# A change to a kernel

A Trainium2 kernel in Tile. Each change is traced through the code before it is run; then its result is given, and at the end why.

## The inputs

From the reference program:

~~~python
kernel_name = 'mk_seq_postln_d1_jaxref_r8_f17f9a'
_drawn_inputs = setup_inputs
def setup_inputs(seed: int=0):
    np.random.seed(seed)
    _w = jnp.asarray
    def _L0_attn_setup():
        import jax, jax.numpy as jnp
        import numpy as np
        H, KV, HD, HID = (32, 8, 128, 512)
        THETA, FACTOR, HI_FF, LO_FF, ORIG_MAX = (500000.0, 8.0, 4.0, 1.0, 1024)
        def _llama3_inv_freq():
            inv = 1.0 / THETA ** (np.arange(0, HD, 2, dtype=np.float64) / HD)
            wavelen = 2.0 * np.pi / inv
            low_wl = ORIG_MAX / LO_FF
            high_wl = ORIG_MAX / HI_FF
            smooth = (ORIG_MAX / wavelen - LO_FF) / (HI_FF - LO_FF)
            scaled = np.where(wavelen > low_wl, inv / FACTOR, inv)
            mid = (wavelen <= low_wl) & (wavelen >= high_wl)
            scaled = np.where(mid, (1 - smooth) * inv / FACTOR + smooth * inv, scaled)
            return scaled.astype(np.float32)
        def _rope_cos_sin(T):
            inv = _llama3_inv_freq()
            pos = np.arange(T, dtype=np.float32)
            freqs = pos[:, None] * inv[None, :]
            emb = np.concatenate([freqs, freqs], axis=-1)
            return (jnp.asarray(np.cos(emb)), jnp.asarray(np.sin(emb)))
        def _rotate_half(x):
            x1, x2 = jnp.split(x, 2, axis=-1)
            return jnp.concatenate([-x2, x1], axis=-1)
        key = jax.random.key(seed)
        ks = jax.random.split(key, 5)
        s = 1.0 / np.sqrt(HID)
        return {'x': jax.random.normal(ks[0], (1, 256, HID), jnp.float32), 'wq': jax.random.normal(ks[1], (HID, H * HD), jnp.float32) * s, 'wk': jax.random.normal(ks[2], (HID, KV * HD), jnp.float32) * s, 'wv': jax.random.normal(ks[3], (HID, KV * HD), jnp.float32) * s, 'wo': jax.random.normal(ks[4], (H * HD, HID), jnp.float32) * s}
    _L0_attn_in = _L0_attn_setup()
    def _L0_ffn_setup():
        import jax, jax.numpy as jnp
        import numpy as np
        RMS_EPS = 1e-05
        key = jax.random.key(seed)
        k1, k2, k3, k4 = jax.random.split(key, 4)
        B, S, H, I = (1, 256, 512, 1792)
        x = jax.random.normal(k1, (B, S, H), dtype=jnp.float32)
        ln_w = jnp.ones((H,), dtype=jnp.float32)
        gate_w = jax.random.normal(k2, (I, H), dtype=jnp.float32) * 0.02
        up_w = jax.random.normal(k3, (I, H), dtype=jnp.float32) * 0.02
        down_w = jax.random.normal(k4, (H, I), dtype=jnp.float32) * 0.02
        return {'x': x, 'ln_w': ln_w, 'gate_w': gate_w, 'up_w': up_w, 'down_w': down_w}
    _L0_ffn_in = _L0_ffn_setup()
    _d = {'L0_attn_x': _L0_attn_in['x'], 'L0_attn_wq': _L0_attn_in['wq'], 'L0_attn_wk': _L0_attn_in['wk'], 'L0_attn_wv': _L0_attn_in['wv'], 'L0_attn_wo': _L0_attn_in['wo'], 'L0_ffn_ln_w': _L0_ffn_in['ln_w'], 'L0_ffn_gate_w': _L0_ffn_in['gate_w'], 'L0_ffn_up_w': _L0_ffn_in['up_w'], 'L0_ffn_down_w': _L0_ffn_in['down_w']}
    _x0 = _d['L0_attn_x']
    _d['L0_attn_x'] = jax.random.normal(jax.random.fold_in(jax.random.key(seed), 1), (1, 1024, 512), dtype=_x0.dtype)
    del _x0
    return _d
def setup_inputs(seed=0):
    import zlib
    import numpy as np
    out = dict(_drawn_inputs(seed))
    spreads = {'L0_ffn_ln_w': (1.0, 0.2)}
    factors = {}
    for name, (base, spread) in spreads.items():
        noise = np.random.default_rng([zlib.crc32(name.encode()), seed]).standard_normal(out[name].shape)
        drawn = base * np.exp(spread * noise) if base else spread * noise
        out[name] = jnp.asarray(drawn.astype(out[name].dtype))
    for name, factor in factors.items():
        out[name] = (out[name] * factor).astype(out[name].dtype)
    return out
~~~

## The kernel

This version passes the check below.

~~~python
import math
from contextlib import ExitStack
import concourse.bass as bass
import concourse.tile as tile
from concourse import mybir
from concourse._compat import with_exitstack
from concourse.masks import make_causal_mask, make_identity
F32 = mybir.dt.float32
AF = mybir.ActivationFunctionType
ALU = mybir.AluOpType
AX = mybir.AxisListType
PSUM = bass.MemoryType.PSUM
P = 128
T = 1024
HID = 512
HEADS = 32
KV = 8
HD = 128
REP = HEADS // KV
INNER = 1792
NT = T // P
NC = HID // P
NI = INNER // P
W = 512
EPS = 1e-5
MASKED = -3.0e38
@with_exitstack
def kernel_body(
    ctx: ExitStack,
    tc: tile.TileContext,
    x: bass.AP,
    wq: bass.AP,
    wk: bass.AP,
    wv: bass.AP,
    wo: bass.AP,
    ln_w: bass.AP,
    gate_t: bass.AP,
    up_t: bass.AP,
    down_t: bass.AP,
    rope_cos: bass.AP,
    rope_sin: bass.AP,
    out: bass.AP,
):
    nc = tc.nc
    scale = 1.0 / math.sqrt(HD)
    const = ctx.enter_context(tc.tile_pool(name="const", bufs=1))
    keep = ctx.enter_context(tc.tile_pool(name="keep", bufs=1))
    wp = ctx.enter_context(tc.tile_pool(name="wp", bufs=5))
    small = ctx.enter_context(tc.tile_pool(name="small", bufs=8))
    ps_s = ctx.enter_context(tc.tile_pool(name="ps_s", bufs=2, space=PSUM))
    ps_t = ctx.enter_context(tc.tile_pool(name="ps_t", bufs=2, space=PSUM))
    ps_m = ctx.enter_context(tc.tile_pool(name="ps_m", bufs=2, space=PSUM))
    def pair(name):
        return ps_s.tile([P, 2 * W], F32, tag="pair", name=name)
    def tbank(name):
        return ps_t.tile([P, 4, P], F32, tag="tbank", name=name)
    def mbank(name):
        return ps_m.tile([P, W], F32, tag="mbank", name=name)
    def stat(tag, name):
        return small.tile([P, 1], F32, tag=tag, name=name)
    def weight(name, src):
        rows, cols = src.shape
        t = wp.tile([P, 4, W], F32, tag="w", name=name)
        nc.sync.dma_start(
            t[:, : rows // P, :cols], src.rearrange("(c p) f -> p c f", p=P)
        )
        return t
    res = [keep.tile([P, HID], F32, tag=f"res{i}", name=f"res{i}") for i in range(NT)]
    for i in range(NT):
        nc.sync.dma_start(res[i], x[i * P : (i + 1) * P, :])
    ident = const.tile([P, P], F32, tag="ident", name="ident")
    make_identity(nc, ident)
    mask = const.tile([P, P], F32, tag="mask", name="mask")
    make_causal_mask(nc, mask, mask_val=MASKED)
    eps = const.tile([P, 1], F32, tag="eps", name="eps")
    nc.gpsimd.memset(eps, EPS)
    lnw = const.tile([P, NC], F32, tag="lnw", name="lnw")
    with ExitStack() as att:
        ap = att.enter_context(tc.tile_pool(name="ap", bufs=1))
        kp = att.enter_context(tc.tile_pool(name="kp", bufs=2))
        qp = att.enter_context(tc.tile_pool(name="qp", bufs=REP + 1))
        pp = att.enter_context(tc.tile_pool(name="pp", bufs=2 * REP))
        tp = att.enter_context(tc.tile_pool(name="tp", bufs=3))
        op = att.enter_context(tc.tile_pool(name="op", bufs=2))
        cos = ap.tile([P, T], F32, tag="cos", name="cos")
        sin = ap.tile([P, T], F32, tag="sin", name="sin")
        xT = ap.tile([P, NC, T], F32, tag="xT", name="xT")
        v = ap.tile([P, NT, KV * HD], F32, tag="v", name="v")
        def group_weights(g):
            wk_g = kp.tile([P, NC, HD], F32, tag="wk", name=f"wk{g}")
            nc.sync.dma_start(
                wk_g,
                wk[:, g * HD : (g + 1) * HD].rearrange("(c p) f -> p c f", p=P),
            )
            cols = slice(g * REP * HD, (g + 1) * REP * HD)
            return wk_g, weight(f"wq{g}", wq[:, cols]), weight(f"wo{g}", wo[cols, :])
        wv_h = [weight("wv0", wv[:, :W])]
        loaded = group_weights(0)
        nc.sync.dma_start(cos, rope_cos)
        nc.sync.dma_start(sin, rope_sin)
        wv_h.append(weight("wv1", wv[:, W:]))
        nc.sync.dma_start(lnw, ln_w.rearrange("(c p) -> p c", p=P))
        for i in range(NT):
            pt = tbank(f"xt_ps{i}")
            for c in range(NC):
                nc.tensor.transpose(pt[:, c, :], res[i][:, c * P : (c + 1) * P], ident)
            nc.vector.tensor_copy(xT[:, :, i * P : (i + 1) * P], pt)
        for h in range(2):
            for j in range(NT):
                pv = mbank(f"v_ps{h}_{j}")
                for c in range(NC):
                    nc.tensor.matmul(
                        pv,
                        lhsT=xT[:, c, j * P : (j + 1) * P],
                        rhs=wv_h[h][:, c, :],
                        start=(c == 0),
                        stop=(c == NC - 1),
                    )
                nc.scalar.copy(v[:, j, h * W : (h + 1) * W], pv)
        def project(dst, w, cols, name):
            for h in range(T // W):
                ts = slice(h * W, (h + 1) * W)
                ps = mbank(f"{name}_ps{h}")
                for c in range(NC):
                    nc.tensor.matmul(
                        ps,
                        lhsT=w[:, c, cols],
                        rhs=xT[:, c, ts],
                        start=(c == 0),
                        stop=(c == NC - 1),
                    )
                a = op.tile([P, W], F32, tag="rope_a", name=f"{name}_a{h}")
                b = op.tile([P, W], F32, tag="rope_b", name=f"{name}_b{h}")
                nc.vector.tensor_tensor(a, ps, cos[:, ts], ALU.mult)
                nc.vector.tensor_tensor(b[:64, :], ps[64:, :], sin[64:, ts], ALU.mult)
                nc.vector.tensor_tensor(b[64:, :], ps[:64, :], sin[:64, ts], ALU.mult)
                nc.gpsimd.tensor_tensor(dst[:, ts], a, b, ALU.add)
        def scores(g, i, h, qT, kT):
            n = (i + 1) * P
            u = f"{g}_{i}_{h}"
            s = pair(f"s{u}")
            for k0 in range(0, n, W):
                k1 = min(n, k0 + W)
                nc.tensor.matmul(
                    s[:, k0:k1],
                    lhsT=qT[:, i * P : (i + 1) * P],
                    rhs=kT[:, k0:k1],
                    start=True,
                    stop=True,
                )
            nc.vector.tensor_tensor(s[:, i * P : n], s[:, i * P : n], mask, ALU.add)
            nmax = stat("nmax", f"nmax{u}")
            nc.vector.tensor_reduce(nmax, s[:, :n], AX.X, ALU.max, negate=True)
            p = pp.tile([P, T], F32, tag="p", name=f"p{u}")
            total = stat("total", f"total{u}")
            nc.scalar.activation(p[:, :n], s[:, :n], AF.Exp, bias=nmax, accum_out=total)
            share = stat("share", f"share{u}")
            nc.vector.reciprocal(share, total)
            nc.gpsimd.tensor_scalar(
                p[:, :n], p[:, :n], share, 1.0, ALU.mult, ALU.mult
            )
            return p
        def values_steps(g, i, probs):
            u = f"{g}_{i}"
            pTs = {}
            o = mbank(f"o{u}")
            oT = op.tile([P, REP, P], F32, tag="oT", name=f"oT{u}")
            def turn(j):
                pt = tbank(f"pt{u}_{j}")
                for h in range(REP):
                    nc.tensor.transpose(
                        pt[:, h, :], probs[h][:, j * P : (j + 1) * P], ident
                    )
                pTs[j] = tp.tile([P, REP, P], F32, tag="pT", name=f"pT{u}_{j}")
                nc.scalar.copy(pTs[j], pt)
            def weigh(j):
                nc.tensor.matmul(
                    o,
                    lhsT=v[:, j, g * HD : (g + 1) * HD],
                    rhs=pTs.pop(j).rearrange("p h q -> p (h q)"),
                    start=(j == 0),
                    stop=(j == i),
                )
                if j == i:
                    nc.vector.tensor_copy(oT.rearrange("p h q -> p (h q)"), o)
            steps = [lambda: turn(0)]
            for j in range(1, i + 1):
                steps.append(lambda j=j: turn(j))
                steps.append(lambda j=j: weigh(j - 1))
            steps.append(lambda: weigh(i))
            return steps, oT
        def project_out(g, i, oT, wo_g):
            y = mbank(f"y{g}_{i}")
            for h in range(REP):
                nc.tensor.matmul(
                    y,
                    lhsT=oT[:, h, :],
                    rhs=wo_g[:, h, :],
                    start=(h == 0),
                    stop=(h == REP - 1),
                )
            nc.vector.tensor_tensor(res[i], y, res[i], ALU.add)
        steps, after, ready = [], None, None
        for g in range(KV):
            wk_g, wq_g, wo_g = loaded
            nc.gpsimd.tensor_scalar(wk_g, wk_g, scale, 1.0, ALU.mult, ALU.mult)
            kT = kp.tile([P, T], F32, tag="kT", name=f"kT{g}")
            project(kT, wk_g, slice(0, HD), f"k{g}")
            qTs = []
            for h in range(REP):
                qTs.append(qp.tile([P, T], F32, tag="qT", name=f"qT{g}_{h}"))
                project(qTs[h], wq_g, slice(h * HD, (h + 1) * HD), f"q{g}_{h}")
            if g + 1 < KV:
                loaded = group_weights(g + 1)
            for i in range(NT):
                probs = []
                for h in range(REP):
                    probs.append(scores(g, i, h, qTs[h], kT))
                    if h == 0 and ready is not None:
                        project_out(*ready)
                        ready = None
                    for step in steps[
                        h * len(steps) // REP : (h + 1) * len(steps) // REP
                    ]:
                        step()
                ready = after
                steps, oT = values_steps(g, i, probs)
                after = (g, i, oT, wo_g)
        if ready is not None:
            project_out(*ready)
        for step in steps:
            step()
        project_out(*after)
    with ExitStack() as ffn:
        fp = ffn.enter_context(tc.tile_pool(name="fp", bufs=1))
        gp = ffn.enter_context(tc.tile_pool(name="gp", bufs=3))
        nT = fp.tile([P, NC, T], F32, tag="nT", name="nT")
        hT = fp.tile([P, NI, T], F32, tag="hT", name="hT")
        def statistics(i, name):
            parts = small.tile([P, 6], F32, tag="bn", name=f"{name}_bn{i}")
            nc.vector.bn_stats(parts, res[i])
            mv = small.tile([P, 2], F32, tag="mv", name=f"{name}_mv{i}")
            nc.vector.bn_aggr(mv, parts)
            return mv
        def rstd(var, factor, name):
            r = stat("rstd", name)
            nc.scalar.activation(r, var, AF.Sqrt, bias=eps, scale=factor)
            nc.vector.reciprocal(r, r)
            return r
        for i in range(NT):
            mv = statistics(i, "ln1")
            r = rstd(mv[:, 1:2], 1.0, f"ln1_r{i}")
            nc.vector.tensor_scalar(
                res[i], res[i], mv[:, 0:1], r, ALU.subtract, ALU.mult
            )
            sq = gp.tile([P, HID], F32, tag="sq", name=f"sq{i}")
            total = stat("total", f"sqsum{i}")
            nc.scalar.activation(sq, res[i], AF.Square, accum_out=total)
            r = rstd(total, 1.0 / HID, f"rms_r{i}")
            n = gp.tile([P, HID], F32, tag="n", name=f"n{i}")
            nc.vector.tensor_scalar(n, res[i], r, None, ALU.mult)
            pt = tbank(f"nt_ps{i}")
            for c in range(NC):
                nc.tensor.transpose(pt[:, c, :], n[:, c * P : (c + 1) * P], ident)
            for c in range(NC):
                nc.vector.tensor_scalar(
                    nT[:, c, i * P : (i + 1) * P],
                    pt[:, c, :],
                    lnw[:, c : c + 1],
                    None,
                    ALU.mult,
                )
        for i0 in range(0, INNER, W):
            i1 = min(INNER, i0 + W)
            wg = weight(f"wg{i0}", gate_t[:, i0:i1])
            wu = weight(f"wu{i0}", up_t[:, i0:i1])
            for m in range(i0 // P, i1 // P):
                cols = slice(m * P - i0, (m + 1) * P - i0)
                for h in range(T // W):
                    ts = slice(h * W, (h + 1) * W)
                    gu = pair(f"gu{m}_{h}")
                    for k, w in enumerate((wg, wu)):
                        for c in range(NC):
                            nc.tensor.matmul(
                                gu[:, k * W : (k + 1) * W],
                                lhsT=w[:, c, cols],
                                rhs=nT[:, c, ts],
                                start=(c == 0),
                                stop=(c == NC - 1),
                            )
                    s = gp.tile([P, W], F32, tag="silu", name=f"silu{m}_{h}")
                    nc.scalar.activation(s, gu[:, :W], AF.Silu)
                    nc.vector.tensor_tensor(hT[:, m, ts], gu[:, W:], s, ALU.mult)
        wd = [
            weight(f"wd{i0}", down_t[i0 : min(INNER, i0 + W), :])
            for i0 in range(0, INNER, W)
        ]
        for i in range(NT):
            y = mbank(f"f{i}")
            for m in range(NI):
                nc.tensor.matmul(
                    y,
                    lhsT=hT[:, m, i * P : (i + 1) * P],
                    rhs=wd[m // 4][:, m % 4, :],
                    start=(m == 0),
                    stop=(m == NI - 1),
                )
            nc.vector.tensor_tensor(res[i], y, res[i], ALU.add)
            mv = statistics(i, "ln2")
            r = rstd(mv[:, 1:2], 1.0, f"ln2_r{i}")
            o = gp.tile([P, HID], F32, tag="o", name=f"o{i}")
            nc.vector.tensor_scalar(o, res[i], mv[:, 0:1], r, ALU.subtract, ALU.mult)
            nc.sync.dma_start(out[i * P : (i + 1) * P, :], o)
def _rope_tables():
    import numpy as np
    theta, factor, hi_ff, lo_ff, orig_max = 500000.0, 8.0, 4.0, 1.0, 1024
    inv = 1.0 / theta ** (np.arange(0, HD, 2, dtype=np.float64) / HD)
    wavelen = 2.0 * np.pi / inv
    low_wl = orig_max / lo_ff
    high_wl = orig_max / hi_ff
    smooth = (orig_max / wavelen - lo_ff) / (hi_ff - lo_ff)
    scaled = np.where(wavelen > low_wl, inv / factor, inv)
    mid = (wavelen <= low_wl) & (wavelen >= high_wl)
    scaled = np.where(mid, (1 - smooth) * inv / factor + smooth * inv, scaled)
    freqs = np.arange(T, dtype=np.float32)[:, None] * scaled.astype(np.float32)[None, :]
    cos, sin = np.cos(freqs).T, np.sin(freqs).T
    return (
        np.ascontiguousarray(np.concatenate([cos, cos])),
        np.ascontiguousarray(np.concatenate([sin, -sin])),
    )
def kernel(**inputs):
    import numpy as np
    from concourse import bacc
    from concourse.bass_utils import run_bass_kernel_spmd
    given = {k: np.asarray(a) for k, a in inputs.items()}
    cos, sin = _rope_tables()
    arrays = {
        "x": given["L0_attn_x"].reshape(T, HID),
        "wq": given["L0_attn_wq"],
        "wk": given["L0_attn_wk"],
        "wv": given["L0_attn_wv"],
        "wo": given["L0_attn_wo"],
        "ln_w": given["L0_ffn_ln_w"],
        "gate_t": given["L0_ffn_gate_w"].T,
        "up_t": given["L0_ffn_up_w"].T,
        "down_t": given["L0_ffn_down_w"].T,
        "rope_cos": cos,
        "rope_sin": sin,
    }
    arrays = {k: np.ascontiguousarray(a) for k, a in arrays.items()}
    nc = bacc.Bacc("TRN2", target_bir_lowering=False, num_devices=1)
    args = [
        nc.dram_tensor(k, a.shape, mybir.dt.from_np(a.dtype), kind="ExternalInput").ap()
        for k, a in arrays.items()
    ]
    out = nc.dram_tensor("out", (T, HID), F32, kind="ExternalOutput").ap()
    with tile.TileContext(nc) as tc:
        kernel_body(tc, *args, out)
    r = run_bass_kernel_spmd(nc, [arrays], core_ids=[0])
    return r.results[0]["out"].reshape(1, T, HID)
~~~

## The check

Each version is built for the chip and then run in the instruction-level simulator with its race detector on. The run must end, and the outputs must be finite and agree with the reference within bounds. A version can fail by a data race, a semaphore race, a deadlock, NaN or inf, wrong values, a read of memory that it has not written, or a refusal by the build. The simulator fills memory that was never written with NaN and refuses most reads of bytes that still belong to an earlier tile. Tile gives a tile its slot at its first write; tiles of one tag take their slots in the order in which the code first writes them, while other ready work may be reordered; a deadlock over slots is found when the kernel is built.

## Change 1, to the kernel above

~~~diff
--- before.py
+++ after.py
@@ -4,7 +4,7 @@
 import concourse.tile as tile
 from concourse import mybir
 from concourse._compat import with_exitstack
-from concourse.masks import make_causal_mask, make_identity
+from concourse.masks import make_identity
 F32 = mybir.dt.float32
 AF = mybir.ActivationFunctionType
 ALU = mybir.AluOpType
@@ -22,6 +22,8 @@
 NC = HID // P
 NI = INNER // P
 W = 512
+Q = 32
+B = P // Q
 EPS = 1e-5
 MASKED = -3.0e38
 @with_exitstack
@@ -45,15 +47,12 @@
     scale = 1.0 / math.sqrt(HD)
     const = ctx.enter_context(tc.tile_pool(name="const", bufs=1))
     keep = ctx.enter_context(tc.tile_pool(name="keep", bufs=1))
-    wp = ctx.enter_context(tc.tile_pool(name="wp", bufs=5))
+    wp = ctx.enter_context(tc.tile_pool(name="wp", bufs=4))
     small = ctx.enter_context(tc.tile_pool(name="small", bufs=8))
     ps_s = ctx.enter_context(tc.tile_pool(name="ps_s", bufs=2, space=PSUM))
-    ps_t = ctx.enter_context(tc.tile_pool(name="ps_t", bufs=2, space=PSUM))
-    ps_m = ctx.enter_context(tc.tile_pool(name="ps_m", bufs=2, space=PSUM))
+    ps_m = ctx.enter_context(tc.tile_pool(name="ps_m", bufs=4, space=PSUM))
     def pair(name):
         return ps_s.tile([P, 2 * W], F32, tag="pair", name=name)
-    def tbank(name):
-        return ps_t.tile([P, 4, P], F32, tag="tbank", name=name)
     def mbank(name):
         return ps_m.tile([P, W], F32, tag="mbank", name=name)
     def stat(tag, name):
@@ -70,53 +69,62 @@
         nc.sync.dma_start(res[i], x[i * P : (i + 1) * P, :])
     ident = const.tile([P, P], F32, tag="ident", name="ident")
     make_identity(nc, ident)
-    mask = const.tile([P, P], F32, tag="mask", name="mask")
-    make_causal_mask(nc, mask, mask_val=MASKED)
+    mask = const.tile([P, Q], F32, tag="mask", name="mask")
+    nc.gpsimd.memset(mask, 0.0)
+    for h in range(REP):
+        nc.gpsimd.affine_select(
+            mask[h * Q : (h + 1) * Q, :],
+            mask[h * Q : (h + 1) * Q, :],
+            pattern=[[-1, Q]],
+            base=0,
+            channel_multiplier=1,
+            compare_op=ALU.is_ge,
+            fill=MASKED,
+        )
     eps = const.tile([P, 1], F32, tag="eps", name="eps")
     nc.gpsimd.memset(eps, EPS)
     lnw = const.tile([P, NC], F32, tag="lnw", name="lnw")
     with ExitStack() as att:
         ap = att.enter_context(tc.tile_pool(name="ap", bufs=1))
-        kp = att.enter_context(tc.tile_pool(name="kp", bufs=2))
-        qp = att.enter_context(tc.tile_pool(name="qp", bufs=REP + 1))
-        pp = att.enter_context(tc.tile_pool(name="pp", bufs=2 * REP))
-        tp = att.enter_context(tc.tile_pool(name="tp", bufs=3))
+        pp = att.enter_context(tc.tile_pool(name="pp", bufs=3))
+        xp = att.enter_context(tc.tile_pool(name="xp", bufs=2))
+        yp = att.enter_context(tc.tile_pool(name="yp", bufs=2))
         op = att.enter_context(tc.tile_pool(name="op", bufs=2))
         cos = ap.tile([P, T], F32, tag="cos", name="cos")
         sin = ap.tile([P, T], F32, tag="sin", name="sin")
         xT = ap.tile([P, NC, T], F32, tag="xT", name="xT")
-        v = ap.tile([P, NT, KV * HD], F32, tag="v", name="v")
         def group_weights(g):
-            wk_g = kp.tile([P, NC, HD], F32, tag="wk", name=f"wk{g}")
+            wk_g = ap.tile([P, NC, HD], F32, tag="wk", name=f"wk{g}")
             nc.sync.dma_start(
                 wk_g,
                 wk[:, g * HD : (g + 1) * HD].rearrange("(c p) f -> p c f", p=P),
             )
             cols = slice(g * REP * HD, (g + 1) * REP * HD)
             return wk_g, weight(f"wq{g}", wq[:, cols]), weight(f"wo{g}", wo[cols, :])
-        wv_h = [weight("wv0", wv[:, :W])]
+        wv_h = weight("wv0", wv[:, :W])
         loaded = group_weights(0)
         nc.sync.dma_start(cos, rope_cos)
         nc.sync.dma_start(sin, rope_sin)
-        wv_h.append(weight("wv1", wv[:, W:]))
         nc.sync.dma_start(lnw, ln_w.rearrange("(c p) -> p c", p=P))
         for i in range(NT):
-            pt = tbank(f"xt_ps{i}")
+            pt = mbank(f"xt_ps{i}").rearrange("p (c t) -> p c t", c=NC)
             for c in range(NC):
                 nc.tensor.transpose(pt[:, c, :], res[i][:, c * P : (c + 1) * P], ident)
             nc.vector.tensor_copy(xT[:, :, i * P : (i + 1) * P], pt)
-        for h in range(2):
+        def values(h, w):
+            v = ap.tile([P, NT, W], F32, tag="v", name=f"v{h}")
             for j in range(NT):
                 pv = mbank(f"v_ps{h}_{j}")
                 for c in range(NC):
                     nc.tensor.matmul(
                         pv,
                         lhsT=xT[:, c, j * P : (j + 1) * P],
-                        rhs=wv_h[h][:, c, :],
+                        rhs=w[:, c, :],
                         start=(c == 0),
                         stop=(c == NC - 1),
                     )
-                nc.scalar.copy(v[:, j, h * W : (h + 1) * W], pv)
+                nc.scalar.copy(v[:, j, :], pv)
+            return v
         def project(dst, w, cols, name):
             for h in range(T // W):
                 ts = slice(h * W, (h + 1) * W)
@@ -134,21 +142,32 @@
                 nc.vector.tensor_tensor(a, ps, cos[:, ts], ALU.mult)
                 nc.vector.tensor_tensor(b[:64, :], ps[64:, :], sin[64:, ts], ALU.mult)
                 nc.vector.tensor_tensor(b[64:, :], ps[:64, :], sin[:64, ts], ALU.mult)
-                nc.gpsimd.tensor_tensor(dst[:, ts], a, b, ALU.add)
-        def scores(g, i, h, qT, kT):
-            n = (i + 1) * P
-            u = f"{g}_{i}_{h}"
+                nc.gpsimd.tensor_tensor(dst(h, a), dst(h, a, a), dst(h, a, b), ALU.add)
+        def keys_at(kT):
+            def at(h, _, src=None):
+                return kT[:, h * W : (h + 1) * W] if src is None else src
+            return at
+        def queries_at(qT, head):
+            def at(h, _, src=None):
+                if src is None:
+                    n = W // Q
+                    return qT[:, h * n : (h + 1) * n, head, :]
+                return src.rearrange("p (n q) -> p n q", q=Q)
+            return at
+        def scores(g, t, qT, kT, x):
+            n = (t + 1) * Q
+            u = f"{g}_{t}"
             s = pair(f"s{u}")
             for k0 in range(0, n, W):
                 k1 = min(n, k0 + W)
                 nc.tensor.matmul(
                     s[:, k0:k1],
-                    lhsT=qT[:, i * P : (i + 1) * P],
+                    lhsT=qT[:, t, :, :].rearrange("p h q -> p (h q)"),
                     rhs=kT[:, k0:k1],
                     start=True,
                     stop=True,
                 )
-            nc.vector.tensor_tensor(s[:, i * P : n], s[:, i * P : n], mask, ALU.add)
+            nc.vector.tensor_tensor(s[:, t * Q : n], s[:, t * Q : n], mask, ALU.add)
             nmax = stat("nmax", f"nmax{u}")
             nc.vector.tensor_reduce(nmax, s[:, :n], AX.X, ALU.max, negate=True)
             p = pp.tile([P, T], F32, tag="p", name=f"p{u}")
@@ -159,36 +178,40 @@
             nc.gpsimd.tensor_scalar(
                 p[:, :n], p[:, :n], share, 1.0, ALU.mult, ALU.mult
             )
-            return p
-        def values_steps(g, i, probs):
+            nc.vector.transpose(
+                x[:, : t + 1, t % B, :],
+                p[:, :n].rearrange("p (b k) -> p b k", k=Q),
+            )
+        def gather(g, i, x):
+            y = yp.tile([P, NT, REP, P], F32, tag="y", name=f"y{g}_{i}")
+            for h in range(REP):
+                for b in range(B):
+                    nc.sync.dma_start(
+                        y[b * Q : (b + 1) * Q, : i + 1, h, :],
+                        x[h * Q : (h + 1) * Q, b : B * (i + 1) : B, :, :].rearrange(
+                            "p j t q -> p j (t q)"
+                        ),
+                    )
+            return y
+        def values_steps(g, i, y):
             u = f"{g}_{i}"
-            pTs = {}
-            o = mbank(f"o{u}")
+            bank = []
             oT = op.tile([P, REP, P], F32, tag="oT", name=f"oT{u}")
-            def turn(j):
-                pt = tbank(f"pt{u}_{j}")
-                for h in range(REP):
-                    nc.tensor.transpose(
-                        pt[:, h, :], probs[h][:, j * P : (j + 1) * P], ident
-                    )
-                pTs[j] = tp.tile([P, REP, P], F32, tag="pT", name=f"pT{u}_{j}")
-                nc.scalar.copy(pTs[j], pt)
+            col = (g % 4) * HD
             def weigh(j):
+                if j == 0:
+                    bank.append(mbank(f"o{u}"))
+                o = bank[0]
                 nc.tensor.matmul(
                     o,
-                    lhsT=v[:, j, g * HD : (g + 1) * HD],
-                    rhs=pTs.pop(j).rearrange("p h q -> p (h q)"),
+                    lhsT=vs[g // 4][:, j, col : col + HD],
+                    rhs=y[:, j, :, :].rearrange("p h q -> p (h q)"),
                     start=(j == 0),
                     stop=(j == i),
                 )
                 if j == i:
-                    nc.vector.tensor_copy(oT.rearrange("p h q -> p (h q)"), o)
-            steps = [lambda: turn(0)]
-            for j in range(1, i + 1):
-                steps.append(lambda j=j: turn(j))
-                steps.append(lambda j=j: weigh(j - 1))
-            steps.append(lambda: weigh(i))
-            return steps, oT
+                    nc.scalar.copy(oT.rearrange("p h q -> p (h q)"), o)
+            return [lambda j=j: weigh(j) for j in range(i + 1)], oT
         def project_out(g, i, oT, wo_g):
             y = mbank(f"y{g}_{i}")
             for h in range(REP):
@@ -200,31 +223,39 @@
                     stop=(h == REP - 1),
                 )
             nc.vector.tensor_tensor(res[i], y, res[i], ALU.add)
+        vs = {0: values(0, wv_h)}
         steps, after, ready = [], None, None
         for g in range(KV):
             wk_g, wq_g, wo_g = loaded
             nc.gpsimd.tensor_scalar(wk_g, wk_g, scale, 1.0, ALU.mult, ALU.mult)
-            kT = kp.tile([P, T], F32, tag="kT", name=f"kT{g}")
-            project(kT, wk_g, slice(0, HD), f"k{g}")
-            qTs = []
+            kT = ap.tile([P, T], F32, tag="kT", name=f"kT{g}")
+            project(keys_at(kT), wk_g, slice(0, HD), f"k{g}")
+            qT = ap.tile([P, T // Q, REP, Q], F32, tag="qT", name=f"qT{g}")
             for h in range(REP):
-                qTs.append(qp.tile([P, T], F32, tag="qT", name=f"qT{g}_{h}"))
-                project(qTs[h], wq_g, slice(h * HD, (h + 1) * HD), f"q{g}_{h}")
+                project(queries_at(qT, h), wq_g, slice(h * HD, (h + 1) * HD), f"q{g}_{h}")
+            if g + 1 == KV // 2:
+                wv_h = weight("wv1", wv[:, W:])
             if g + 1 < KV:
                 loaded = group_weights(g + 1)
             for i in range(NT):
-                probs = []
-                for h in range(REP):
-                    probs.append(scores(g, i, h, qTs[h], kT))
-                    if h == 0 and ready is not None:
+                if g == KV // 2 and i == 1:
+                    vs[1] = values(1, wv_h)
+                x = xp.tile([P, T // Q, B, Q], F32, tag="x", name=f"x{g}_{i}")
+                for b in range(1, B):
+                    nc.gpsimd.memset(x[:, i * B + b, :b, :], 0.0)
+                for b in range(B):
+                    scores(g, i * B + b, qT, kT, x)
+                    if b == 0 and ready is not None:
                         project_out(*ready)
                         ready = None
-                    for step in steps[
-                        h * len(steps) // REP : (h + 1) * len(steps) // REP
-                    ]:
-                        step()
+                    if b:
+                        for step in steps[
+                            (b - 1) * len(steps) // 3 : b * len(steps) // 3
+                        ]:
+                            step()
                 ready = after
-                steps, oT = values_steps(g, i, probs)
+                y = gather(g, i, x)
+                steps, oT = values_steps(g, i, y)
                 after = (g, i, oT, wo_g)
         if ready is not None:
             project_out(*ready)
@@ -259,7 +290,7 @@
             r = rstd(total, 1.0 / HID, f"rms_r{i}")
             n = gp.tile([P, HID], F32, tag="n", name=f"n{i}")
             nc.vector.tensor_scalar(n, res[i], r, None, ALU.mult)
-            pt = tbank(f"nt_ps{i}")
+            pt = mbank(f"nt_ps{i}").rearrange("p (c t) -> p c t", c=NC)
             for c in range(NC):
                 nc.tensor.transpose(pt[:, c, :], n[:, c * P : (c + 1) * P], ident)
             for c in range(NC):
~~~

### Trace

1. Hunks in order.
- Imports drop `make_causal_mask`. Constants `Q = 32`, `B = 4`.
- `wp` goes from 5 slots to 4. `ps_t` goes; `ps_m` has 4 banks.
- `mask` becomes [128,32], built by a memset and four `affine_select` calls.
- `kp`, `qp`, `tp` go. `xp`, `yp` come with 2 slots each, `pp` drops to 3, and wk, kT, qT, v are single slots in `ap`.
- `wv1` loads late; x transposes use `mbank`; `values` makes half of v.
- `project` writes through `dst(...)`; qT is [P,32,4,32].
- `scores` takes 32 queries of 4 heads, then a Vector transpose into `x`.
- `gather` moves x to y by 16 DMAs; `weigh` reads y.
- The main loop is rescheduled; the FFN transposes use `mbank`.

2. PSUM. `pair` is 4 KiB per partition, 2 banks by 2 slots; `mbank` is 4. The total is 8 banks, exactly the 8 that the Trainium skill gives.

3. SBUF in the attention scope, KiB per partition: res 16, wp 32, cos and sin 8, xT 16, v 16, wk 2, kT 4, qT 16, pp 12, xp 32, yp 32, op 12. That is 198. Const and small add about 2.2, so about 200.2 against the roughly 208 usable that the Trainium skill states. In the FFN scope hT 56, nT 16, gp 24, res 16 and wp 32 are smaller. Space holds.

4. Projection. For queries `dst(h, a)` is `qT[:, h*16:(h+1)*16, head, :]`, [P,16,32]; `dst(h, a, a)` is `a` viewed as [P,16,32]. Query 512h+32n+q lands at block 16h+n. For keys all three are [P,512]. Operands are SBUF on GpSimd, so no PSUM is touched. `lhsT=qT[:, t, :, :]` is 128 contiguous elements, so score row 32h+q is head h, query 32t+q. All four heads are written before scores.

5. Mask. Does each band get the right triangle? With `base=0, channel_multiplier=1` on `mask[h * Q : (h + 1) * Q, :]`, the condition is q-k >= 0 if the channel counts from the slice's first partition. Were it an absolute partition, band 1 would keep everything. The code passes base 0 in each of four separate calls, which only makes sense for a relative channel, but the Trainium skill does not say. This remains a residual risk. All 128 rows are written by the memset first.

6. Softmax range. t=0: n=32, mask on columns 0:32. t=17: n=576, matmul pieces 0:512 and 512:576, mask on 544:576. t=31: n=1024, mask on 992:1024. Every read column has been written, and no matmul crosses a bank. Each row retains its diagonal, so total > 0; masked entries exponentiate to 0.

7. Vector transpose. Input [128, t+1, 32], output `x[:, : t + 1, t % B, :]`, [128, t+1, 32] with block step 128. The Trainium skill says the Vector transpose gives independently transposed 32×32 blocks, which is what is wanted: x[32h+k, kb, t%4, q] = p[32h+q, kb, k]. Both operands are SBUF and float32. The three-dimensional form is two block lists in the same order; whether the builder accepts it is not printed.

8. Unwritten parts of x. For i, sub-tile b writes key blocks 0..4i+b. Block 4i+b' therefore lacks subs 0..b'-1. `nc.gpsimd.memset(x[:, i * B + b, :b, :], 0.0)` for b=1..3 covers exactly those: at i=0 block 1 sub 0, block 2 subs 0,1, block 3 subs 0..2. At i=7 blocks 29, 30, 31 likewise. All 4(i+1) blocks are full.

9. Gather. `y[b*32+k, j, h, t*32+q]` takes x[32h+k, 4j+b, t, q]. The key is 128j+32b+k, which is y's partition in chunk j, matching `v[:, j, ...]`. Shapes are [32, i+1, 128] both sides; at i=0 the slice b:4:4 has one block, at i=7 b:32:4 has eight. The partition comes from dim 0 alone, and later steps stay inside the row, as the Trainium skill demands of an SBUF-side DMA. `weigh(j)` reads only j<=i, all written.

10. v halves. `vs[1] = values(1, wv_h)` runs at g=4, i=1. Does v0 still have readers? The steps of (3,7) were run during (4,0), b=1..3 (8 steps split 0:2, 2:5, 5:8). Steps of (4,0) run later in (4,1) and look up `vs[g // 4]` at call time, with col 0. No old reader follows. wv1 was loaded in g=3, and the name `wv_h` still means it.

11. Weight slots, A..D. wv0 A, wq0 B, wo0 C, wq1 D, wo1 A after values(0). g=1: wq2 B, wo2 D after wq1's projection. g=2: wq3 and wo3 take C and B. g=3: wv1 A, wq4 C, and wo4 needs wo2's D, released by `project_out` of (2,7) in (3,1). Can that close a cycle, as gathers follow wo4 in the code? project_out(2,7) needs y(2,7), gathered before wo4 in the code, and comes after scores (3,1,0), whose x slot needs only gather(2,7). Nothing before it needs gather(3,0), whose steps come at b>=1. No cycle.

12. g=4: wq5 takes C; wo5 waits for wo3 or wv1. Both go in (4,1): `values(1)` needs v0 free, which (3,7)'s steps give, and project_out(3,7) follows b=0. Neither needs gather(4,0), coded after wo5. From g=5 only two wo tiles and one wq are live, so a slot is free. At the end four `wd` tiles need exactly 4 slots, taken as wg and wu finish.

13. Other slots. x(g,i+2) waits for gather(g,i), issued earlier. y(g,i) waits for the steps of (g,i-2), run in (g,i-1). `oT` is written at the end of (g,i+1) and read at b=0 of (g,i+2); the next is written later in that trip. `mbank` o is taken in `weigh(0)`, so its order is the write order, and it is released within its trip; pv, y and projections release themselves. kT and qT wait on scores of the previous group, which need nothing from the next.

14. Step slices. With len 1 the third slice 0:1 runs the step; all steps run once. At the end project_out(7,6), steps of (7,7), project_out(7,7). `project_out` reads oT[:, h, :] in (h q) order, which matches y's.

15. Weighing. The layouts, zero fill, slots, banks and space all close. The riskiest new access is gather's read of x's future sub-blocks, closed by the three memsets. Left open are the channel origin of `affine_select` on a partition slice (wrong values) and the builder's view of the three-dimensional Vector transpose. The forecast is a pass.

Verdict before the run: it passes the check (chance of passing: 77 in 100).

### Result

The version passed the check.

## Why change 1 passed

A near version deadlocked:

~~~text
DeadlockException: Deadlock detected!
Tile wk6_4355 (needed by I-4356, InstDMACopy from kernel.py::98) is waiting for a slot of tag 'wk' of pool 'ap' (bufs=1); all of that tag's slots are held by wk5_3511.
Tile wo5_3515 (needed by I-3516, InstDMACopy from kernel.py::63) is waiting for a slot of tag 'w' of pool 'wp' (bufs=4); all of that tag's slots are held by wo3_1923, wo4_2720, wq5_3513, wv1_2714.
Tile v1_3603 (needed by I-3609, InstTensorCopy from kernel.py::126) is waiting for a slot of tag 'v' of pool 'ap' (bufs=1); all of that tag's slots are held by v0_188.
[cut]
~~~

From that version to this one:

~~~diff
--- before.py
+++ after.py
@@ -194,13 +194,16 @@
                     )
             return y
-        def values_steps(g, i, y, v):
+        def values_steps(g, i, y):
             u = f"{g}_{i}"
-            o = mbank(f"o{u}")
+            bank = []
             oT = op.tile([P, REP, P], F32, tag="oT", name=f"oT{u}")
             col = (g % 4) * HD
             def weigh(j):
+                if j == 0:
+                    bank.append(mbank(f"o{u}"))
+                o = bank[0]
                 nc.tensor.matmul(
                     o,
-                    lhsT=v[:, j, col : col + HD],
+                    lhsT=vs[g // 4][:, j, col : col + HD],
                     rhs=y[:, j, :, :].rearrange("p h q -> p (h q)"),
                     start=(j == 0),
@@ -221,5 +224,5 @@
                 )
             nc.vector.tensor_tensor(res[i], y, res[i], ALU.add)
-        v = values(0, wv_h)
+        vs = {0: values(0, wv_h)}
         steps, after, ready = [], None, None
         for g in range(KV):
@@ -237,5 +240,5 @@
             for i in range(NT):
                 if g == KV // 2 and i == 1:
-                    v = values(1, wv_h)
+                    vs[1] = values(1, wv_h)
                 x = xp.tile([P, T // Q, B, Q], F32, tag="x", name=f"x{g}_{i}")
                 for b in range(1, B):
@@ -253,5 +256,5 @@
                 ready = after
                 y = gather(g, i, x)
-                steps, oT = values_steps(g, i, y, v)
+                steps, oT = values_steps(g, i, y)
                 after = (g, i, oT, wo_g)
         if ready is not None:
~~~

The tightest place is the handover of the single `v` slot at g=4, i=1. `values(1, wv_h)` writes v1 there, while the steps of (4,0) are still to run, in the b loop of the same trip. In this version those steps read `vs[g // 4]` when called, so they use v1. The last readers of v0 are the steps of (3,7), run during (4,0), so v0 is released.

The near version passed `v` into `values_steps` at the end of (4,0), when it still named v0. v1 then needed v0's slot, and v0 waited for `weigh` calls coded after v1. Likely the banks close the cycle: eight `pv` tiles precede that `o` in tag `mbank`, with four slots, and their copies wait for v1. The message names the first link: v1_3603 waits while v0_188 holds `v`. The stalled wv1 and wo3 also explain wo5_3515's wait; wk6 likely follows from the same bank stall, as the projection that reads wk5 comes after v1's `pv` tiles in tag `mbank`.

The rule, slots at first write and first writes in code order per tag, comes from the stated check. So the moved `mbank` call alone changes no slot order. Were there no deadlock, the near version's (4,0) would read the wrong heads' values (not run).

The trace in hindsight. Step 10 decided it: call-time lookup of `vs[g // 4]`, and the (3,7) steps as v0's last readers. Step 12 added that neither `values(1)` nor project_out(3,7) needs gather(4,0); the near message's four holders, wo3, wo4, wq5 and wv1, match its slot count. Step 15 ranked gather's zero fill as riskiest, whereas the near version broke at the v handover, which step 10 had closed.

Step 5 rested on a guess about the channel origin in `affine_select`, and step 7 left the builder's view of the three-dimensional Vector transpose open. The pass settles both for the build and the simulator; it settles nothing about the chip.

To carry over. When one tile is split into two that take turns in one slot and work is deferred through closures, check which tile each deferred call binds, and that the old tile's last reader comes before the new tile's first write in code order.
